# A change to a kernel

A Trainium2 kernel in Tile for eight cores. Each change is traced through the code before it is run; then its result is given, and at the end why.

## The inputs

From the reference program:

~~~python
kernel_name = 'mk_macaron_d1_jaxref_r4_3ccc56'
~~~

The reference program's inputs, by name, type and shape, before any split over the cores:

~~~text
L0_attn_x: bfloat16 [8, 512, 256]
L0_attn_wq_w: bfloat16 [256, 256]
L0_attn_wk_w: bfloat16 [256, 256]
L0_attn_wv_w: bfloat16 [256, 256]
L0_attn_q_norm_w: bfloat16 [256]
L0_attn_k_norm_w: bfloat16 [256]
L0_attn_alpha_w: bfloat16 [1, 16384]
L0_attn_theta_w: bfloat16 [1, 16384]
L0_attn_eta_w: bfloat16 [1, 16384]
L0_attn_mem_w0: bfloat16 [512, 256]
L0_attn_mem_w1: bfloat16 [256, 512]
L0_attn_mem_ln_w: bfloat16 [256]
L0_ffn_router_w: bfloat16 [256, 8]
L0_ffn_router_b: bfloat16 [8]
L0_ffn_sw1: bfloat16 [256, 512]
L0_ffn_sb1: bfloat16 [512]
L0_ffn_sw2: bfloat16 [512, 256]
L0_ffn_sb2: bfloat16 [256]
L0_ffn_rw1: bfloat16 [8, 256, 512]
L0_ffn_rb1: bfloat16 [8, 512]
L0_ffn_rw2: bfloat16 [8, 512, 256]
L0_ffn_rb2: bfloat16 [8, 256]
~~~

## The kernel

This version passes the check below. Parts that the changes do not touch are left out, as marked.

~~~python
from concourse import mybir
from concourse.masks import make_identity
BF = mybir.dt.bfloat16
F32 = mybir.dt.float32
I32 = mybir.dt.int32
ALU = mybir.AluOpType
ACT = mybir.ActivationFunctionType
AX = mybir.AxisListType.X
G8 = [list(range(8))]
AXES = ("core_a", "core_b", "hbm")
NCH = 8
NKA, NEA, NFILL = 8, 5, 5
MAGIC = 1585592812.0 + 30000.0
RP, RQ, RC = 3.335, 5.0016, 0.375
def input_shard_spec():
    return {
        "L0_attn_x": (AXES, None, None),
        "L0_attn_mem_w0": (AXES, None),
        "L0_attn_mem_w1": (None, AXES),
    }
def kernel(tc, ins, outs):
    nc = tc.nc
    out = outs[0]
    I = lambda n: ins["L0_" + n][:]
    V, S, P, T = nc.vector, nc.scalar, nc.gpsimd, nc.tensor
    with nc.allow_low_precision(reason="per-partition partial sums rounded once to bf16"), tc.sbuf_pool(name="const", bufs=1) as cp, tc.sbuf_pool(name="wk", bufs=1) as wk, \
            tc.sbuf_pool(name="wk2", bufs=2) as wk2, tc.sbuf_pool(name="sm", bufs=2) as sm, \
            tc.psum_pool(name="ps", bufs=1) as pp:
        UPT = ["hps", "ysum"]
        def ct(shape, dt, name):
            return cp.tile(shape, dt, name=name)
        X0 = ct([128, 4, 256], BF, "X0")
        nc.sync.dma_start(out=X0[:], in_=I("attn_x")[0].rearrange("(j p) d -> p j d", p=128))
        warm = ct([128, 1], F32, "warm")
        V.memset(warm[:], 0.0)
# ... lines 36 to 38 left out
        rbr = ct([1, 8], BF, "rbr")
        nc.sync.dma_start(out=rbr[:], in_=I("ffn_router_b").unsqueeze(0))
        b1raw = ct([36, 128], BF, "b1raw")
        b2 = ct([9, 256], BF, "b2")
        nc.sync.dma_start(out=b1raw[0:32], in_=I("ffn_rb1").rearrange("e (m p) -> (e m) p", p=128))
        nc.sync.dma_start(out=b1raw[32:36], in_=I("ffn_sb1").rearrange("(m p) -> m p", p=128))
        nc.sync.dma_start(out=b2[0:8], in_=I("ffn_rb2"))
        nc.sync.dma_start(out=b2[8:9], in_=I("ffn_sb2").unsqueeze(0))
        w1 = [ct([128, 2, 512], BF, f"w1_{e}") for e in range(9)]
        w2 = [ct([128, 4, 256], BF, f"w2_{e}") for e in range(9)]
        wraw = {nm: ct([128, 2, 256], BF, f"w{nm}raw") for nm in ("q", "k", "v")}
        m0raw = ct([64, 256], BF, "m0raw")
        m1raw = ct([128, 2, 64], BF, "m1raw")
        aw = ct([128, 3, 256], BF, "aw")
        nraw = ct([1, 2, 256], BF, "nraw")
        lnraw = ct([2, 128], BF, "lnraw")
        def load_w(nm):
            nc.sync.dma_start(out=wraw[nm][:], in_=I(f"attn_w{nm}_w").rearrange("(k p) h -> p k h", p=128))
        for e in range(9):
            s1 = I("ffn_rw1")[e] if e < 8 else I("ffn_sw1")
# ... lines 59 to 64 left out
            if e == 6:
                nc.sync.dma_start(out=nraw[:, 0, :], in_=I("attn_q_norm_w").unsqueeze(0))
                nc.sync.dma_start(out=nraw[:, 1, :], in_=I("attn_k_norm_w").unsqueeze(0))
                nc.sync.dma_start(out=lnraw[:], in_=I("attn_mem_ln_w").rearrange("(k p) -> k p", p=128))
                nc.sync.dma_start(out=m0raw[:], in_=I("attn_mem_w0"))
                nc.sync.dma_start(out=m1raw[:], in_=I("attn_mem_w1").rearrange("(k p) h -> p k h", p=128))
        for i, nm in enumerate(("alpha", "eta", "theta")):
            for h in range(2):
                nc.sync.dma_start(out=aw[64 * h:64 * h + 64, i, :], in_=I(f"attn_{nm}_w")[0].rearrange("(n d) -> n d", d=256))
        load_w("q")
        ident = ct([128, 128], BF, "ident")
# ... lines 76 to 92 left out
        def rsq(dst, src, scale, eps, n):
            tmp = sm.tile([128, n], F32, name=f"rsq{n}")
            V.tensor_scalar(out=tmp[:], in0=src, scalar1=scale, scalar2=eps, op0=ALU.mult, op1=ALU.add)
            P.tensor_tensor(out=dst, in0=tmp[:], in1=mhalf[:].broadcast_to((128, n)), op=ALU.pow)
        class Cyc:
            def __init__(self, tags):
                self.tags, self.i = tags, 0
            def __call__(self, shape, dt, name):
                self.i += 1
                return pp.tile(shape, dt, name=name, tag=self.tags[self.i % len(self.tags)])
        pro_up, pro_dn = Cyc(["bu0", "bu1", "hps"]), Cyc(["ysum"])
        k0_ps, k1_ps = Cyc(["misc"]), Cyc(["yp0"])
        def tp(dst, src, k, m, q=pro_dn):
            t_ = q([128, 512], BF, "tpp")
            T.transpose(t_[0:m, 0:k], src, ident[0:k, 0:k])
            V.tensor_copy(dst, t_[0:m, 0:k])
        b1 = ct([128, 36], F32, "b1")
        wT = {nm: ct([128, 2, 256], BF, f"w{nm}T") for nm in ("q", "k", "v")}
        lnM = ct([128, 2], F32, "lnM0")
        nbc = ct([128, 2, 256], F32, "nbc")
        Wb = wk2.tile([128, 512], BF, name="Wb")
        M = wk2.tile([128, 512], F32, name="M")
        def prep_w(nm):
            for a in range(2):
                t_ = pro_dn([128, 256], BF, "tpp")
                for b in range(2):
                    T.transpose(t_[:, 128 * b:128 * b + 128], wraw[nm][:, b, 128 * a:128 * a + 128], ident[:])
                V.tensor_copy(wT[nm][:, a, :], t_[:])
        def prep_misc():
            tp(lnM[:], lnraw[:], 2, 128)
            nps = pro_dn([128, 512], F32, "nps")
            T.matmul(nps[:], lhsT=ones1[:], rhs=nraw[:].rearrange("o a d -> o (a d)"), start=True, stop=True)
            V.tensor_copy(nbc[:].rearrange("p a d -> p (a d)"), nps[:])
        def prep_mem():
            for k in range(2):
                tp(Wb[:, 64 * k:64 * k + 64], m0raw[:, 128 * k:128 * k + 128], 64, 128)
                dupw = sm.tile([128, 2, 64], BF, name="dupw")
                P.tensor_copy(dupw[:], m1raw[:, k, :].unsqueeze(1).broadcast_to((128, 2, 64)))
                tp(Wb[:, 256 + 128 * k:384 + 128 * k], dupw[:].rearrange("p a b -> p (a b)"), 128, 128)
            P.tensor_copy(Wb[:, 128:256], m1raw[:].rearrange("p a b -> p (a b)"))
            P.tensor_copy(M[:], Wb[:])
        xTs = ct([128, 4, 2, 128], BF, "xTs")
        wE = [ct([128, 9], F32, f"wE{j}") for j in range(4)]
        def ln_a(X):
            st = sm.tile([128, 6], F32, name="st")
            V.bn_stats(out=st[:], in_=X)
            mv = sm.tile([128, 2], F32, name="mv")
            V.bn_aggr(out=mv[:], in_=st[:])
            rstd = sm.tile([128, 1], F32, name="rstd")
            rsq(rstd[:], mv[:, 1:2], 1.0, 1e-5, 1)
            return mv, rstd
        def ln_b(X, mv, rstd):
            nmr = sm.tile([128, 1], F32, name="nmr")
            V.scalar_tensor_tensor(out=nmr[:], in0=mv[:, 0:1], scalar=-1.0, in1=rstd[:], op0=ALU.mult, op1=ALU.mult)
            hi = sm.tile([128, 256], BF, name="hi")
            V.tensor_scalar(out=hi[:], in0=X, scalar1=rstd[:], scalar2=nmr[:], op0=ALU.mult, op1=ALU.add)
            return nmr, hi
        def pre(j, X, acc, up, dn, tail=False, fast=False):
# ... lines 151 to 153 left out
            xf = wk.tile([128, 256], F32, name="xf")
            lo = wk.tile([128, 256], BF, name="lo")
# ... lines 156 to 170 left out
            xl = wk.tile([128, 2, 128], BF, name="xl")
# ... lines 172 to 176 left out
            for k in range(2):
                T.matmul(lgp[:], lhsT=xl[:, k, :], rhs=rw[:, k, :], start=False, stop=False)
            T.matmul(lgp[:], lhsT=ones1[:], rhs=rbr[:], start=False, stop=True)
            yield
            lg = sm.tile([128, 8], F32, name="lg")
            V.tensor_copy(lg[:], lgp[:])
            mx = sm.tile([128, 8], F32, name="mx")
            V.max(out=mx[:], in_=lg[:])
            d = sm.tile([128, 8], F32, name="d")
            V.tensor_scalar(out=d[:], in0=lg[:], scalar1=mx[:, 0:1], scalar2=None, op0=ALU.subtract)
            yield
            th = sm.tile([128, 8], F32, name="th")
            S.activation(th[:], d[:], ACT.Tanh, scale=0.5)
            yield
            den = sm.tile([128, 8], F32, name="den")
            V.tensor_scalar(out=den[:], in0=th[:], scalar1=-1.0, scalar2=1.0, op0=ALU.mult, op1=ALU.add)
            V.reciprocal(den[:], den[:])
            ex = sm.tile([128, 8], F32, name="ex")
            V.scalar_tensor_tensor(out=ex[:], in0=th[:], scalar=1.0, in1=den[:], op0=ALU.add, op1=ALU.mult)
            sme = sm.tile([128, 1], F32, name="sme")
            V.reduce_sum(out=sme[:], in_=ex[:], axis=AX)
# ... lines 198 to 202 left out
            wb = sm.tile([128, 9], BF, name="wb")
# ... lines 204 to 207 left out
            wTs = sm.tile([9, 128], BF, name="wTs")
            V.tensor_copy(wTs[:], wTp[0:9, :])
            yield
            bp = dn([128, 256], F32, "bp")
            T.matmul(bp[:], lhsT=wTs[:], rhs=b2[:], start=True, stop=True)
            V.tensor_tensor(out=acc, in0=bp[:], in1=X, op=ALU.add)
            yield
        def up_u(j, e, up, tag):
            u_ = up([128, 4, 128], F32, "up")
            for m in range(4):
                for k in range(2):
                    T.matmul(u_[:, m, :], lhsT=w1[e][:, k, 128 * m:128 * m + 128], rhs=xTs[:, j, k, :], start=(k == 0), stop=(k == 1))
            h1 = wk2.tile([128, 4, 128], BF, name="h1", tag=tag)
            for m in range(4):
                S.activation(h1[:, m, :], u_[:, m, :], ACT.Gelu, bias=b1[:, 4 * e + m:4 * e + m + 1])
            return h1
        def dn_u(e, h1, dn):
            d_ = dn([128, 256], F32, "dn")
            for m in range(4):
                T.matmul(d_[:], lhsT=h1[:, m, :], rhs=w2[e][:, m, :], start=(m == 0), stop=(m == 3))
            return d_
        def acc_u(j, e, d_, acc, fin):
            V.scalar_tensor_tensor(out=(fin if e == 8 else acc), in0=d_[:], scalar=wE[j][:, e:e + 1], in1=acc, op0=ALU.mult, op1=ALU.add)
        def experts(j, acc, fin, up, dn, tag="h1"):
            h1 = up_u(j, 0, up, tag)
            for e in range(9):
                yield "P"
                hn = up_u(j, e + 1, up, tag) if e < 8 else None
                d_ = dn_u(e, h1, dn)
                h1 = hn
                yield "D"
                acc_u(j, e, d_, acc, fin)
        def run(g):
            for _ in g:
                pass
        nrm_all = [ct([128, 8, 2], BF, f"nrm{t}") for t in range(NCH)]
        dln_all = [ct([128, 8, 2], F32, f"dln{t}") for t in range(NCH)]
        kk_all = [ct([128, 2048], BF, f"kka{t}") for t in range(NCH)]
        kT_all = [t_[:, 0:1024].rearrange("p (k R n) -> p k R n", k=2, R=8) for t_ in kk_all]
        ktm_all = [t_[:, 1024:2048].rearrange("p (b d) -> p b d", b=4) for t_ in kk_all]
        yr = [ct([128, 8, 128], BF, f"yr{t}") for t in range(2)]
        dyT_all = [ct([128, 2, 8, 64], BF, f"dyTa{t}") for t in range(2)]
# ... lines 250 to 253 left out
        fX = [kk_all[j][:].rearrange("p (R d) -> p R d", R=8) for j in range(4)]
        shared = [t_[:] for t_ in nrm_all + dln_all + kk_all + yr + dyT_all + dytm_all + sc_all + [fW0, fW1]]
        X1 = ct([128, 4, 256], F32, "X1")
        ktm = ct([128, 4, 256], BF, "ktm")
        kTo = ct([128, 8, 2, 64], BF, "kTo")
        VK = ct([128, 8, 2, 64], F32, "VK")
# ... lines 260 to 265 left out
        with tc.collective(replica_groups=G8, shared_outs=shared, sems=70) as cc:
            semi = [0]
            def bc(dst, src, acq, **kw):
                s_ = cc.sems[semi[0]]
                semi[0] += 1
                n = cc.remote_dma_broadcast_einops(dst, src, remote_sem=s_, **kw)
                cc.wait_inc(s_, n, acquire=[acq])
            def rms_a(nm, j, dn):
                ps = dn([128, 256], F32, "pj")
                for k in range(2):
                    T.matmul(ps[:], lhsT=xn2Ts[:, j, k, :], rhs=wT[nm][:, k, :], start=(k == 0), stop=(k == 1))
                th = wk.tile([128, 256], F32, name="pth")
                S.activation(th[:], ps[:], ACT.Tanh, scale=0.5)
                return ps, th
            def rms_b(ps, th):
                u = sm.tile([128, 256], F32, name="pu_")
                V.scalar_tensor_tensor(out=u[:], in0=th[:], scalar=1.0, in1=ps[:], op0=ALU.add, op1=ALU.mult)
                return u
            def rms_c(u):
                ms = sm.tile([128, 1], F32, name="ms")
                jk = wk.tile([128, 256], BF, name="junk")
                S.activation(jk[:], u[:], ACT.Square, accum_out=ms[:])
                return ms
            def rms_d(ms):
                r = sm.tile([128, 1], F32, name="pr")
                rsq(r[:], ms[:], 1.0 / 256, 4e-6, 1)
                return r
            def rms_e(widx, r, u, dst):
                V.scalar_tensor_tensor(out=dst, in0=u[:], scalar=r[:], in1=nbc[:, widx, :], op0=ALU.mult, op1=ALU.mult)
            def kv_block(j, up, dn):
                X = X1[:, j, :]
# ... lines 297 to 305 left out
                dots = sm.tile([128, 3], BF, name="dots")
                for i in range(3):
                    junk = sm.tile([128, 256], BF, name="junk2")
                    V.scalar_tensor_tensor(out=junk[:], in0=hi[:], scalar=1.0, in1=aw[:, i, :], op0=ALU.mult, op1=ALU.mult, accum_out=dots[:, i:i + 1])
                yield "P"
                ps, th = rms_a("k", j, dn)
                yield "XD"
                u = rms_b(ps, th)
                yield "P"
                ms = rms_c(u)
                kps = up([128, 512], F32, "kps")
                dps = kps[:, 256:262].rearrange("p (a b) -> p a b", b=3)
                for h in range(2):
                    T.matmul(dps[:, h, :], lhsT=hm[:, h, :], rhs=dots[:], start=True, stop=True)
                ps = kps[:, 0:256].rearrange("p (a b) -> p a b", b=128)
                for k in range(2):
                    for kk in range(2):
                        T.matmul(ps[:, k, :], lhsT=wT["v"][:, kk, 128 * k:128 * k + 128], rhs=xn2Ts[:, j, kk, :], start=(kk == 0), stop=(kk == 1))
                th = wk.tile([128, 2, 128], F32, name="vth")
                S.activation(th[:], ps, ACT.Tanh, scale=0.5)
                yield "XD"
                r = rms_d(ms)
                sc = sm.tile([128, 2, 3], F32, name="sc")
                V.tensor_copy(sc[:], dps)
                scs = sm.tile([128, 2, 2], F32, name="scs")
                V.tensor_copy(scs[:], sc[:, :, 0:2])
                bc(sc_all[j][:], scs[:].rearrange("p h i -> p (h i)"), sc_all[j][:], repeat="R p f -> S p R f")
                vv = wk.tile([128, 2, 128], F32, name="vv")
                V.scalar_tensor_tensor(out=vv[:], in0=th[:], scalar=1.0, in1=ps, op0=ALU.add, op1=ALU.mult)
                yield "XD"
                rms_e(1, r, u, ktm[:, j, :])
                for h in range(2):
                    t = 2 * j + h
                    bc(ktm_all[t], ktm[64 * h:64 * h + 64, j, :], ktm_all[t], repeat="R (a b) f -> S (R a) b f", sizes=dict(b=4))
                yield "P"
                t_ = up([128, 2, 128], BF, "tpk")
                for k in range(2):
                    T.transpose(t_[:, k, :], ktm[:, j, 128 * k:128 * k + 128], ident[:])
                S.copy(kTo[:, 2 * j:2 * j + 2].rearrange("p c k n -> p k c n"), t_[:].rearrange("p k (c n) -> p k c n", n=64))
                yield "XD"
                for h in range(2):
                    t = 2 * j + h
                    bc(kT_all[t], kTo[:, t], kT_all[t], repeat="R p k f -> S p k R f")
                for k in range(2):
                    V.scalar_tensor_tensor(out=VK[:, 2 * j:2 * j + 2, k, :], in0=vv[:, k, :].rearrange("p (c n) -> p c n", n=64), scalar=0.5, in1=kTo[:, 2 * j:2 * j + 2, k, :], op0=ALU.mult, op1=ALU.subtract)
                done[f"k{j}T"] = True
                yield 'XD'
                be = sm.tile([128, 4], F32, name="be")
                V.reduce_sum(out=be[:], in_=sc_all[j][:].rearrange("p R c -> p c R"), axis=AX)
                yield "P"
                tht = sm.tile([128, 4], F32, name="tht")
                S.activation(tht[:], be[:], ACT.Tanh, scale=0.5 / 8)
                tht2 = sm.tile([128, 2], F32, name="tht2")
# ... lines 359 to 365 left out
            def q_block(j, up, dn):
                ps, th = rms_a("q", j, dn)
                yield "XD"
                u = rms_b(ps, th)
                yield "P"
                ms = rms_c(u)
                yield "XD"
                r = rms_d(ms)
                yield "XD"
                rms_e(0, r, u, qtm[:, j, :])
                qb = sm.tile([128, 256], BF, name="qb")
                V.tensor_copy(qb[:], qtm[:, j, :])
                yield "P"
                t_ = up([128, 2, 128], BF, "tpq")
                for k in range(2):
                    T.transpose(t_[:, k, :], qb[:, 128 * k:128 * k + 128], ident[:])
                S.copy(qT[:, j], t_[:])
                yield "XD"
                V.tensor_tensor(out=qtm[:, j, :], in0=qtm[:, j, :], in1=X1[:, j, :], op=ALU.add)
            done, cur = {}, [0]
            class Thread:
                def __init__(self, items):
                    self.items, self.g, self.kind, self.win = list(items), None, None, -1
                def pick(self):
                    if self.g is None:
                        for it in self.items:
                            if it[3] is None or done.get(it[3]):
                                self.items.remove(it)
                                self.name, self.g, self.kind, _ = it
                                return
                def ready(self, cls=None):
                    self.pick()
                    if self.g is None or ("X" in self.kind and self.win == cur[0]):
                        return False
                    return cls is None or cls in self.kind
                def step(self):
                    self.win = cur[0]
                    try:
                        self.kind = next(self.g)
                    except StopIteration:
                        done[self.name] = True
                        self.g = None
            def window():
                cur[0] += 1
            def pump(th_, cls=None, n=1):
                for _ in range(n):
                    if not th_.ready(cls):
                        return
                    th_.step()
            def finish(name, *ths):
                while not done.get(name):
                    window()
                    for th_ in ths:
                        if not done.get(name):
                            pump(th_)
            bg_up, bg_dn, bg_k = Cyc(["bu0"]), Cyc(["bd"]), Cyc(["bu1"])
            def blk(j):
                return X1[:, j, :]
            p_ps = Cyc(["misc", "yp0"])
            tp(b1[:], b1raw[:], 36, 128)
            for j in range(4):
                run(pre(j, X0[:, j, :], blk(j), p_ps, p_ps))
            run(experts(0, blk(0), blk(0), Cyc(["hps", "bu1"]), Cyc(["yp1"]), "h1"))
            prep_w("k")
            prep_w("v")
            prep_misc()
            prep_mem()
            prep_w("q")
            K0 = kv_block(0, k0_ps, k0_ps)
            for _ in range(NKA):
                next(K0)
            E1 = experts(1, blk(1), blk(1), bg_up, bg_dn, "h1b")
            for _ in range(1 + 2 * NEA):
                next(E1)
            man = tc.manual_schedule()
            man.__enter__()
            Et = Thread([("f1", E1, "P", None), ("f2", experts(2, blk(2), blk(2), bg_up, bg_dn, "h1b"), "P", "f1"), ("f3", experts(3, blk(3), blk(3), bg_up, bg_dn, "h1b"), "P", "f2")])
            kv = [kv_block(j, bg_k, bg_k) for j in range(4)]
            qb = [q_block(j, bg_k, bg_k) for j in range(4)]
            Kt = Thread([("k1", kv[1], "D", "f1"), ("k2", kv[2], "D", "f2"), ("k3", kv[3], "D", "f3"), ("q0", qb[0], "P", "f1"), ("q1", qb[1], "P", "k1"), ("q2", qb[2], "P", "k2"), ("q3", qb[3], "P", "k3")])
            while not done.get("k0T"):
                next(K0)
                pump(Et)
            for _ in range(NFILL):
                window()
                pump(Et, "D")
                pump(Et, "P")
                pump(Kt)
            run(K0)
            epsr = ct([2, 64], BF, "epsr")
            ones2b = ct([2, 128], BF, "ones2b")
            V.memset(ones2b[:], 1.0)
            eh = 1e-6
            import struct
            bits = struct.unpack("<I", struct.pack("<f", eh))[0]
# ... lines 461 to 463 left out
            E = None
            Sx = lnS = None
            clip = None
            HAs = hps = None
            def b2_(a):
                return a.unsqueeze(1).broadcast_to((128, 2, 64))
            def st64(n):
                return wk.tile([128, 64], F32, name=n)
            hot = [None]
            def heat(n):
                if done.get("f3"):
                    if hot[0] is None:
                        hot[0] = pp.tile([128, 512], F32, name="hot", tag="bu0")
                    for _ in range(n):
                        T.matmul(hot[0][:], lhsT=ident[:], rhs=w1[0][:, 0, :], start=True, stop=True)
            for t in range(NCH):
                be_ = beta[:, t:t + 1]
# ... lines 481 to 484 left out
                if t == 0:
                    hps = pp.tile([128, 512], F32, name="hps", tag="hps")
                    for h in range(2):
                        for k in range(2):
                            T.matmul(hps[64 * h:64 * h + 64, 0:256], lhsT=Wb[:, 64 * k:64 * k + 64], rhs=kTt[:, k, 4 * h:4 * h + 4, :].rearrange("p b n -> p (b n)"), start=(k == 0), stop=(k == 1))
                    Hc = hps[:, 0:256]
                else:
                    Hs = wk2.tile([128, 256], F32, name="Hs")
                    Hc = Hs[:]
                tT = wk2.tile([128, 256], F32, name="tT")
                uT = wk2.tile([128, 256], BF, name="uT")
                ysend = wk2.tile([128, 8, 2, 64], BF, name="ysend")
                hv = [slice(0, 128), slice(128, 256)]
                if t > 0:
                    clip = sm.tile([128, 1], F32, name="clip")
                    V.reciprocal(clip[:], tot[:])
                for c in hv:
                    if t > 0:
                        V.scalar_tensor_tensor(out=Hs[:, c], in0=hgp[:, c], scalar=clip[:], in1=HAs[:, c], op0=ALU.mult, op1=ALU.add)
                    S.activation(tT[:, c], Hc[:, c], ACT.Tanh, scale=0.5)
                if t > 0:
                    Wn = wk2.tile([128, 512], BF, name="Wb")
                    V.scalar_tensor_tensor(out=Wn[:, 256:512], in0=gp[:, 256:512], scalar=clip[:], in1=A[:, 256:512], op0=ALU.mult, op1=ALU.add)
                W1T = Wb if t == 0 else Wn
                yps = [pp.tile([128, 2, 256], F32, name=f"yp{h}", tag=f"yp{h}") for h in range(2)]
                for c in hv:
                    V.scalar_tensor_tensor(out=uT[:, c], in0=tT[:, c], scalar=1.0, in1=Hc[:, c], op0=ALU.add, op1=ALU.mult)
                    for h in range(2):
                        for k in range(2):
                            T.matmul(yps[h][:, k, c], lhsT=W1T[64 * h:64 * h + 64, 256 + 128 * k:384 + 128 * k], rhs=uT[64 * h:64 * h + 64, c], start=True, stop=True)
                heat(3)
                if t > 0:
                    cG = wk2.tile([128, 512], F32, name="cG")
# ... lines 518 to 525 left out
                if t > 0:
                    S.activation(cG[:, 128:512], gp[:, 128:512], ACT.Copy, scale=clip[:])
                bc(yr[t % 2][:], ysend[:].rearrange("p b k n -> p b (k n)"), yr[t % 2][:], rearrange="R p S f -> S p R f")
                window()
                pump(Et, "D")
                pump(Et, "P")
                if t in (2, 4, 6):
                    finish("k%d" % (t // 2), Kt, Et)
                if t > 0:
                    V.tensor_tensor(out=Wn[:, 0:128], in0=A[:, 0:128], in1=cG[:, 0:128], op=ALU.add)
                    lnN = sm.tile([128, 2], F32, name="lnN")
                    V.scalar_tensor_tensor(out=lnN[:], in0=red[:], scalar=clip[:], in1=lnA[:], op0=ALU.mult, op1=ALU.add)
                    lnSn = sm.tile([128, 2], F32, name="lnSn")
                    if E is None:
                        V.tensor_scalar(out=lnSn[:], in0=red[:], scalar1=clip[:], scalar2=None, op0=ALU.mult)
                    else:
                        V.scalar_tensor_tensor(out=lnSn[:], in0=red[:], scalar=clip[:], in1=lnE[:], op0=ALU.mult, op1=ALU.add)
                    lnS, Wb, lnM = lnSn, Wn, lnN
                hps2 = pp.tile([128, 512], F32, name="hps2", tag="hps")
                Hp = hps2[:, 0:256]
                kv = kTt.rearrange("p k R (a b) -> p k b (R a)", b=4)
                for b in range(4):
                    for k in range(2):
                        T.matmul(hps2[:, 64 * b:64 * b + 64], lhsT=kv[:, k, b], rhs=Wb[:, 64 * k:64 * k + 64], start=(k == 0), stop=(k == 1))
                sps = pp.tile([128, 512], F32, name="sps", tag="misc")
                sps3 = pp.tile([128, 512], F32, name="sps3", tag="yp1")
                S1, S2, S3 = sps[:, 0:64], sps3[:, 64:128], sps3[:, 0:64]
                T.matmul(S1, lhsT=ones2b[:], rhs=epsr[:], start=True, stop=False)
                t2 = wk2.tile([128, 256], F32, name="t2")
                S.activation(t2[:], Hp, ACT.Tanh, scale=0.5)
                Hsb = wk2.tile([128, 256], F32, name="Hsb")
                S.copy(Hsb[:], Hp)
                cln = sm.tile([128, 2], F32, name="cln")
                V.tensor_scalar(out=cln[:], in0=lnM[:], scalar1=ct_, scalar2=None, op0=ALU.mult)
                L2 = sm.tile([128, 2], F32, name="L2")
                V.tensor_tensor(out=L2[:], in0=cln[:], in1=lnM[:], op=ALU.mult)
                ncln = sm.tile([128, 2], F32, name="ncln")
                V.tensor_scalar(out=ncln[:], in0=cln[:], scalar1=-1.0, scalar2=None, op0=ALU.mult)
                LA = wk.tile([128, 2, 64], F32, name="LA")
                L2b = wk.tile([128, 2, 128], BF, name="L2b")
                cVK = wk.tile([128, 2, 64], F32, name="cVK")
# ... lines 567 to 569 left out
                if t > 0:
                    Mn = wk2.tile([128, 512], F32, name="M")
# ... lines 572 to 574 left out
                    else:
                        Sn = wk2.tile([128, 512], F32, name="Sn")
# ... lines 577 to 579 left out
                window()
                pump(Et, 'D')
                sg = wk2.tile([128, 256], F32, name="sg")
                V.tensor_scalar(out=sg[:], in0=t2[:], scalar1=0.5, scalar2=0.5, op0=ALU.mult, op1=ALU.add)
                htm = wk2.tile([128, 4, 2, 64], BF, name="htm")
# ... lines 585 to 587 left out
                window()
                pump(Kt, "D")
                ysum = pp.tile([128, 512], F32, name="ysum", tag="ysum")
                for r_ in range(8):
                    T.matmul(ysum[:, 0:128], lhsT=ident[:], rhs=yr[t % 2][:, r_, :], start=(r_ == 0), stop=(r_ == 7))
                yv = ysum[:, 0:128].rearrange("p (k n) -> p k n", k=2)
                y2 = wk.tile([128, 2, 64], BF, name="y2")
                S.activation(y2[:], yv, ACT.Square)
                lay = wk.tile([128, 2, 64], BF, name="lay")
                V.tensor_tensor(out=lay[:], in0=LA[:], in1=yv, op=ALU.mult)
                T.matmul(S1, lhsT=onesD[:], rhs=y2[:, 0, :], start=False, stop=False)
                T.matmul(S1, lhsT=onesD[:], rhs=y2[:, 1, :], start=False, stop=True)
                for k in range(2):
                    T.matmul(S2, lhsT=L2b[:, k, :], rhs=y2[:, k, :], start=(k == 0), stop=(k == 1))
                for k in range(2):
                    T.matmul(S3, lhsT=onesD[:], rhs=lay[:, k, :], start=(k == 0), stop=(k == 1))
                L2y = wk.tile([128, 2, 64], F32, name="L2y")
# ... lines 605 to 607 left out
                window()
                pump(Et, "P")
                pump(Kt, "P")
                heat(7)
                z0, q1, q2, q3, r = map(st64, ("z0", "q1", "q2", "q3", "r"))
                p_, r2, q_, r3, t_ = map(st64, ("p_", "r2", "q_", "r3", "t_"))
                u1 = wk.tile([128, 2, 64], F32, name="u1")
                u2 = wk.tile([128, 2, 64], F32, name="u2")
# ... lines 616 to 618 left out
                V.scalar_tensor_tensor(out=q3[:], in0=q2[:], scalar=RP, in1=q2[:], op0=ALU.add, op1=ALU.mult)
                V.scalar_tensor_tensor(out=r[:], in0=q3[:], scalar=RQ, in1=z0[:], op0=ALU.add, op1=ALU.mult)
                V.tensor_tensor(out=r2[:], in0=r[:], in1=r[:], op=ALU.mult)
                V.tensor_tensor(out=p_[:], in0=r[:], in1=S2, op=ALU.mult)
                P.tensor_tensor(out=u2[:], in0=LA[:], in1=b2_(r[:]), op=ALU.mult)
                V.tensor_tensor(out=r3[:], in0=r2[:], in1=r[:], op=ALU.mult)
                V.tensor_tensor(out=q_[:], in0=p_[:], in1=S3, op=ALU.subtract)
                V.tensor_tensor(out=u1[:], in0=L2y[:], in1=b2_(r2[:]), op=ALU.mult)
                V.tensor_tensor(out=t_[:], in0=q_[:], in1=r3[:], op=ALU.mult)
                V.tensor_tensor(out=u1[:], in0=u2[:], in1=u1[:], op=ALU.subtract)
                v_ = wk.tile([128, 2, 64], F32, name="v_")
                V.tensor_tensor(out=v_[:], in0=b2_(t_[:]), in1=yv, op=ALU.mult)
                dyT = wk.tile([128, 2, 64], BF, name="dyT")
                V.tensor_tensor(out=dyT[:], in0=v_[:], in1=u1[:], op=ALU.add)
                dva, dma = dyT_all[t % 2], dytm_all[t % 2]
                bc(dva[:], dyT[:], dva[:], repeat="R p k f -> S p k R f")
                tpd = pp.tile([128, 512], BF, name="tpd", tag="misc")
                for k in range(2):
                    T.transpose(tpd[0:64, 128 * k:128 * k + 128], dyT[:, k, :], ident[:])
                dytm = wk.tile([64, 256], BF, name="dytm")
                S.copy(dytm[:], tpd[0:64, 0:256])
                bc(dma[:], dytm[:], dma[:], repeat="R (a b) f -> S (R a) b f", sizes=dict(b=4))
                a_ = wk2.tile([128, 4, 64], F32, name="a_")
                V.scalar_tensor_tensor(out=a_[:], in0=sgv, scalar=1.0, in1=htm[:, :, 0, :], op0=ALU.subtract, op1=ALU.mult)
                ds = wk2.tile([128, 4, 64], F32, name="ds")
                P.tensor_tensor(out=ds[:], in0=sgv, in1=a_[:], op=ALU.subtract)
                P.tensor_copy(htm[:, :, 1, :], htm[:, :, 0, :])
                window()
                pump(Et, "D")
                pump(Et, "P")
                pump(Kt, None, 2)
                heat(2)
                yh = wk.tile([128, 2, 64], F32, name="yh")
                V.tensor_tensor(out=yh[:], in0=b2_(r[:]), in1=yv, op=ALU.mult)
                dsend = sm.tile([128, 2], F32, name="dsend")
                e1 = wk.tile([128, 2, 64], F32, name="e1")
                for k in range(2):
                    V.scalar_tensor_tensor(out=e1[:, k, :], in0=yh[:, k, :], scalar=ncln[:, k:k + 1], in1=cVK[:, k, :], op0=ALU.mult, op1=ALU.add)
                for k in range(2):
                    e2 = wk.tile([128, 64], F32, name="e2")
                    V.scalar_tensor_tensor(out=e2[:], in0=e1[:, k, :], scalar=1.0, in1=yh[:, k, :], op0=ALU.mult, op1=ALU.mult, accum_out=dsend[:, k:k + 1])
                bc(dln_all[t][:], dsend[:], dln_all[t][:], repeat="R p f -> S p R f")
                if t > 0:
                    E = wk.tile([128, 512], F32, name="E")
                    S.activation(E[:], Sx[:], ACT.Copy, scale=et_)
                dhp = pp.tile([128, 2, 256], F32, name="dhp", tag="yp0")
                dh = dhp[:, 0, :].rearrange("p (b n) -> p b n", n=64)
                dv = dva[:].rearrange("p k R (a b) -> p k b (R a)", b=4)
                for b in range(4):
                    for k in range(2):
                        T.matmul(dh[:, b, :], lhsT=dv[:, k, b], rhs=Wb[:, 128 + 64 * k:192 + 64 * k], start=(k == 0), stop=(k == 1))
                dH = wk2.tile([128, 4, 64], BF, name="dH")
                V.tensor_tensor(out=dH[:], in0=dh, in1=ds[:], op=ALU.mult)
                gp = pp.tile([128, 512], F32, name="gp", tag="ysum")
                nsend = sm.tile([128, 2], BF, name="nsend")
                g0 = pp.tile([128, 512], F32, name="g0", tag="misc")
                tps = g0[:, 128:145]
                jk = wk2.tile([128, 256], BF, name="gjunk")
# ... lines 677 to 685 left out
                red = sm.tile([128, 2], F32, name="red")
                V.reduce_sum(out=red[:], in_=dln_all[t][:].rearrange("p R c -> p c R"), axis=AX)
                dq = sm.tile([128, 1], BF, name="dq")
                dqj = sm.tile([128, 2], F32, name="dqj")
                V.scalar_tensor_tensor(out=dqj[:], in0=red[:], scalar=1.0, in1=red[:], op0=ALU.mult, op1=ALU.mult, accum_out=dq[:])
                A = wk2.tile([128, 512], F32, name="A")
# ... lines 692 to 695 left out
                heat(1)
                if not last:
                    Gb = wk2.tile([128, 128], BF, name="Gb")
                    S.copy(Gb[:], g0[:, 0:128])
                T.matmul(tps[:, 16:17], lhsT=onesb[:], rhs=dq[:], start=True, stop=True)
                if not last:
                    if t in (1, 3, 5):
                        finish("k%dT" % (t // 2 + 1), Kt, Et)
                    kTn = kT_all[t + 1]
                    hps = pp.tile([128, 512], F32, name="hps", tag="hps")
                    def hmm(src, dst):
                        for h in range(2):
                            for k in range(2):
                                T.matmul(dst[64 * h:64 * h + 64, :], lhsT=src[:, 64 * k:64 * k + 64], rhs=kTn[:, k, 4 * h:4 * h + 4, :].rearrange("p b n -> p (b n)"), start=(k == 0), stop=(k == 1))
                if not last:
                    Ab = wk2.tile([128, 128], BF, name="Ab")
                    V.tensor_copy(Ab[:], A[:, 0:128])
                    hmm(Ab, hps[:, 0:256])
                    HAs = wk2.tile([128, 256], F32, name="HAs")
                    S.copy(HAs[:], hps[:, 0:256])
                T.matmul(tps[:, 0:16], lhsT=onesb[:], rhs=nrm_all[t][:].rearrange("p R c -> p (R c)"), start=True, stop=True)
                if not last:
                    hgp = pp.tile([128, 256], F32, name="hgp", tag="yp1")
# ... lines 719 to 721 left out
                lnA = sm.tile([128, 2], F32, name="lnA")
                if t == 0:
                    E = lnE = None
                    V.tensor_scalar(out=lnA[:], in0=lnM[:], scalar1=be_, scalar2=None, op0=ALU.mult)
                else:
                    lnE = sm.tile([128, 2], F32, name="lnE")
                    V.tensor_scalar(out=lnE[:], in0=lnS[:], scalar1=et_, scalar2=None, op0=ALU.mult)
                    V.scalar_tensor_tensor(out=lnA[:], in0=lnM[:], scalar=be_, in1=lnE[:], op0=ALU.mult, op1=ALU.add)
                window()
                pump(Et, "D")
                pump(Et, "P")
                pump(Kt, None, 2)
                heat(4)
                tot = sm.tile([128, 1], F32, name="tot")
# ... lines 736 to 738 left out
            Wn = wk2.tile([128, 512], BF, name="Wb")
            clip = sm.tile([128, 1], F32, name="clip")
# ... lines 741 to 743 left out
            lnN = sm.tile([128, 2], F32, name="lnN")
            V.scalar_tensor_tensor(out=lnN[:], in0=red[:], scalar=clip[:], in1=lnA[:], op0=ALU.mult, op1=ALU.add)
            Wb, lnM = Wn, lnN
            bc(fW0[:], Wb[:, 0:128].rearrange("p (k n) -> p k n", k=2), fW0[:], repeat="R p k f -> S p k R f")
            bc(fW1[:], Wb[0:64, 256:512], fW1[:], repeat="R (a b) f -> S (R a) b f", sizes=dict(b=4))
            for n_ in range(4):
                finish("q%d" % n_, Kt, Et)
            man.__exit__(None, None, None)
            w0v = fW0[:].rearrange("p k R (a b) -> p k b (R a)", b=4)
            t_up, t_dn = Cyc(["bu0", "bu1"]), Cyc(["bd", "yp1"])
            r_all = Cyc(["misc", "ysum", "hps", "yp0"])
            X2 = qtm
            def read(j, r_ps):
# ... lines 757 to 760 left out
                th = wk2.tile([128, 4, 128], F32, name="qth")
                S.activation(th[:], hp[:], ACT.Tanh, scale=0.5)
                yield
                uq = wk2.tile([128, 4, 128], BF, name="uq")
                V.scalar_tensor_tensor(out=uq[:], in0=th[:], scalar=1.0, in1=hp[:], op0=ALU.add, op1=ALU.mult)
                yq = r_ps([128, 256], F32, "yq")
                for b in range(4):
                    T.matmul(yq[:], lhsT=uq[:, b, :], rhs=fW1[:, b, :], start=(b == 0), stop=(b == 3))
                yield
                jk = wk.tile([128, 256], BF, name="junk")
                ms = sm.tile([128, 1], F32, name="ms")
# ... lines 772 to 779 left out
                yield
                yield from pre(j, X2[:, j, :], blk(j), r_ps, r_ps, j == 0, j == 0)
            rd = [read(j, r_all) for j in range(4)]
            next(rd[0])
            lnd = wk.tile([128, 2, 128], F32, name="lnd")
            lnp = pp.tile([128, 512], F32, name="lnp", tag="misc")
# ... lines 786 to 788 left out
            lnb = wk.tile([128, 256], F32, name="lnb")
# ... lines 790 to 792 left out
            for j in range(4):
                xo = sm.tile([128, 256], BF, name="xo")
# ... lines 795 to 806 left out
~~~

## The check

Each version is built for the chip and then run in the instruction-level simulator with its race detector on. The run must end, and the outputs must be finite and agree with the reference within bounds. A version can fail by a data race, a semaphore race, a deadlock, NaN or inf, wrong values, a read of memory that it has not written, or a refusal by the build. The simulator fills memory that was never written with NaN and refuses most reads of bytes that still belong to an earlier tile. Tile gives a tile its slot at its first write; tiles of one tag take their slots in the order in which the code first writes them, while other ready work may be reordered; a deadlock over slots is found when the kernel is built.

## Change 1, to the kernel above

~~~diff
--- before.py
+++ after.py
@@ -112,25 +112,25 @@
         nbc = ct([128, 2, 256], F32, "nbc")
         Wb = wk2.tile([128, 512], BF, name="Wb")
         M = wk2.tile([128, 512], F32, name="M")
-        def prep_w(nm):
-            for a in range(2):
-                t_ = pro_dn([128, 256], BF, "tpp")
+        def prep_w(nm, a, q):
+            if True:
+                t_ = q([128, 256], BF, "tpp")
                 for b in range(2):
                     T.transpose(t_[:, 128 * b:128 * b + 128], wraw[nm][:, b, 128 * a:128 * a + 128], ident[:])
                 V.tensor_copy(wT[nm][:, a, :], t_[:])
-        def prep_misc():
-            tp(lnM[:], lnraw[:], 2, 128)
-            nps = pro_dn([128, 512], F32, "nps")
+        def prep_misc(q):
+            tp(lnM[:], lnraw[:], 2, 128, q)
+            nps = q([128, 512], F32, "nps")
             T.matmul(nps[:], lhsT=ones1[:], rhs=nraw[:].rearrange("o a d -> o (a d)"), start=True, stop=True)
             V.tensor_copy(nbc[:].rearrange("p a d -> p (a d)"), nps[:])
-        def prep_mem():
-            for k in range(2):
-                tp(Wb[:, 64 * k:64 * k + 64], m0raw[:, 128 * k:128 * k + 128], 64, 128)
-                dupw = sm.tile([128, 2, 64], BF, name="dupw")
-                P.tensor_copy(dupw[:], m1raw[:, k, :].unsqueeze(1).broadcast_to((128, 2, 64)))
-                tp(Wb[:, 256 + 128 * k:384 + 128 * k], dupw[:].rearrange("p a b -> p (a b)"), 128, 128)
-            P.tensor_copy(Wb[:, 128:256], m1raw[:].rearrange("p a b -> p (a b)"))
-            P.tensor_copy(M[:], Wb[:])
+        def prep_mem(k, q):
+            tp(Wb[:, 64 * k:64 * k + 64], m0raw[:, 128 * k:128 * k + 128], 64, 128, q)
+            dupw = sm.tile([128, 2, 64], BF, name="dupw")
+            P.tensor_copy(dupw[:], m1raw[:, k, :].unsqueeze(1).broadcast_to((128, 2, 64)))
+            tp(Wb[:, 256 + 128 * k:384 + 128 * k], dupw[:].rearrange("p a b -> p (a b)"), 128, 128, q)
+            if k == 1:
+                P.tensor_copy(Wb[:, 128:256], m1raw[:].rearrange("p a b -> p (a b)"))
+                P.tensor_copy(M[:], Wb[:])
         xTs = ct([128, 4, 2, 128], BF, "xTs")
         wE = [ct([128, 9], F32, f"wE{j}") for j in range(4)]
         def ln_a(X):
@@ -274,7 +274,7 @@
                 ps = dn([128, 256], F32, "pj")
                 for k in range(2):
                     T.matmul(ps[:], lhsT=xn2Ts[:, j, k, :], rhs=wT[nm][:, k, :], start=(k == 0), stop=(k == 1))
-                th = wk.tile([128, 256], F32, name="pth")
+                th = wk2.tile([128, 256], F32, name="pth")
                 S.activation(th[:], ps[:], ACT.Tanh, scale=0.5)
                 return ps, th
             def rms_b(ps, th):
@@ -321,7 +321,7 @@
                 for k in range(2):
                     for kk in range(2):
                         T.matmul(ps[:, k, :], lhsT=wT["v"][:, kk, 128 * k:128 * k + 128], rhs=xn2Ts[:, j, kk, :], start=(kk == 0), stop=(kk == 1))
-                th = wk.tile([128, 2, 128], F32, name="vth")
+                th = wk2.tile([128, 2, 128], F32, name="vth")
                 S.activation(th[:], ps, ACT.Tanh, scale=0.5)
                 yield "XD"
                 r = rms_d(ms)
@@ -330,13 +330,14 @@
                 scs = sm.tile([128, 2, 2], F32, name="scs")
                 V.tensor_copy(scs[:], sc[:, :, 0:2])
                 bc(sc_all[j][:], scs[:].rearrange("p h i -> p (h i)"), sc_all[j][:], repeat="R p f -> S p R f")
-                vv = wk.tile([128, 2, 128], F32, name="vv")
+                vv = wk2.tile([128, 2, 128], F32, name="vv")
                 V.scalar_tensor_tensor(out=vv[:], in0=th[:], scalar=1.0, in1=ps, op0=ALU.add, op1=ALU.mult)
                 yield "XD"
                 rms_e(1, r, u, ktm[:, j, :])
-                for h in range(2):
+                def send_tm(h):
                     t = 2 * j + h
                     bc(ktm_all[t], ktm[64 * h:64 * h + 64, j, :], ktm_all[t], repeat="R (a b) f -> S (R a) b f", sizes=dict(b=4))
+                send_tm(0)
                 yield "P"
                 t_ = up([128, 2, 128], BF, "tpk")
                 for k in range(2):
@@ -346,6 +347,7 @@
                 for h in range(2):
                     t = 2 * j + h
                     bc(kT_all[t], kTo[:, t], kT_all[t], repeat="R p k f -> S p k R f")
+                send_tm(1)
                 for k in range(2):
                     V.scalar_tensor_tensor(out=VK[:, 2 * j:2 * j + 2, k, :], in0=vv[:, k, :].rearrange("p (c n) -> p c n", n=64), scalar=0.5, in1=kTo[:, 2 * j:2 * j + 2, k, :], op0=ALU.mult, op1=ALU.subtract)
                 done[f"k{j}T"] = True
@@ -423,35 +425,62 @@
                 return X1[:, j, :]
             p_ps = Cyc(["misc", "yp0"])
             tp(b1[:], b1raw[:], 36, 128)
-            for j in range(4):
+            for j in range(2):
                 run(pre(j, X0[:, j, :], blk(j), p_ps, p_ps))
-            run(experts(0, blk(0), blk(0), Cyc(["hps", "bu1"]), Cyc(["yp1"]), "h1"))
-            prep_w("k")
-            prep_w("v")
-            prep_misc()
-            prep_mem()
-            prep_w("q")
-            K0 = kv_block(0, k0_ps, k0_ps)
-            for _ in range(NKA):
-                next(K0)
-            E1 = experts(1, blk(1), blk(1), bg_up, bg_dn, "h1b")
-            for _ in range(1 + 2 * NEA):
-                next(E1)
             man = tc.manual_schedule()
             man.__enter__()
-            Et = Thread([("f1", E1, "P", None), ("f2", experts(2, blk(2), blk(2), bg_up, bg_dn, "h1b"), "P", "f1"), ("f3", experts(3, blk(3), blk(3), bg_up, bg_dn, "h1b"), "P", "f2")])
-            kv = [kv_block(j, bg_k, bg_k) for j in range(4)]
+            def more():
+                for j in (2, 3):
+                    q_ = Cyc(["misc"])
+                    yield from pre(j, X0[:, j, :], blk(j), q_, q_)
+                q_ = Cyc(["misc"])
+                for nm in "kv":
+                    for a in range(2):
+                        prep_w(nm, a, q_)
+                        yield
+                prep_misc(q_)
+                yield
+                prep_mem(0, q_)
+                yield
+                prep_mem(1, q_)
+                yield
+                for a in range(2):
+                    prep_w("q", a, q_)
+                    yield
+            Mt = more()
+            def pm(n=1):
+                for _ in range(n):
+                    next(Mt, None)
+            Ea = Thread([("f0", experts(0, blk(0), blk(0), Cyc(["bu0"]), Cyc(["bd"]), "h1"), "P", None)])
+            Eb = Thread([("f1", experts(1, blk(1), blk(1), Cyc(["bu1"]), Cyc(["yp1"]), "h1b"), "P", None)])
+            Ec = Thread([("f2", experts(2, blk(2), blk(2), Cyc(["hps"]), Cyc(["ysum"]), "h1"), "P", None)])
+            pump(Ea)
+            pump(Eb)
+            for e in range(9):
+                pump(Ea)
+                pm()
+                pump(Ea)
+                pm(e >= 5)
+                pump(Eb)
+                pm()
+                pump(Eb)
+            kv = [kv_block(0, Cyc(["bu0"]), Cyc(["bu0"])), kv_block(1, Cyc(["bu1"]), Cyc(["bu1"])), kv_block(2, bg_k, bg_k), kv_block(3, bg_k, bg_k)]
             qb = [q_block(j, bg_k, bg_k) for j in range(4)]
-            Kt = Thread([("k1", kv[1], "D", "f1"), ("k2", kv[2], "D", "f2"), ("k3", kv[3], "D", "f3"), ("q0", qb[0], "P", "f1"), ("q1", qb[1], "P", "k1"), ("q2", qb[2], "P", "k2"), ("q3", qb[3], "P", "k3")])
-            while not done.get("k0T"):
-                next(K0)
-                pump(Et)
-            for _ in range(NFILL):
+            K0, K1 = Thread([("k0", kv[0], "D", None)]), Thread([("k1", kv[1], "D", None)])
+            Et = Thread([("f3", experts(3, blk(3), blk(3), bg_up, bg_dn, "h1b"), "P", None)])
+            Kt = Thread([("k2", kv[2], "D", None), ("k3", kv[3], "D", "f3"), ("q0", qb[0], "P", None), ("q1", qb[1], "P", None), ("q2", qb[2], "P", "k2"), ("q3", qb[3], "P", "k3")])
+            while not (done.get("k0T") and done.get("k1T")):
                 window()
-                pump(Et, "D")
-                pump(Et, "P")
-                pump(Kt)
-            run(K0)
+                if not done.get("k0T"):
+                    pump(K0)
+                pump(Ec)
+                if not done.get("k1T"):
+                    pump(K1)
+                pm(1)
+            pm(20)
+            while not done.get("f2"):
+                pump(Ec)
+            finish("k0", K0)
             epsr = ct([2, 64], BF, "epsr")
             ones2b = ct([2, 128], BF, "ones2b")
             V.memset(ones2b[:], 1.0)
@@ -489,9 +518,9 @@
                             T.matmul(hps[64 * h:64 * h + 64, 0:256], lhsT=Wb[:, 64 * k:64 * k + 64], rhs=kTt[:, k, 4 * h:4 * h + 4, :].rearrange("p b n -> p (b n)"), start=(k == 0), stop=(k == 1))
                     Hc = hps[:, 0:256]
                 else:
-                    Hs = wk2.tile([128, 256], F32, name="Hs")
+                    Hs = wk.tile([128, 256], F32, name="Hs")
                     Hc = Hs[:]
-                tT = wk2.tile([128, 256], F32, name="tT")
+                tT = wk.tile([128, 256], F32, name="tT")
                 uT = wk2.tile([128, 256], BF, name="uT")
                 ysend = wk2.tile([128, 8, 2, 64], BF, name="ysend")
                 hv = [slice(0, 128), slice(128, 256)]
@@ -529,7 +558,9 @@
                 window()
                 pump(Et, "D")
                 pump(Et, "P")
-                if t in (2, 4, 6):
+                if t == 1:
+                    finish("k1", K1)
+                if t in (4, 6):
                     finish("k%d" % (t // 2), Kt, Et)
                 if t > 0:
                     V.tensor_tensor(out=Wn[:, 0:128], in0=A[:, 0:128], in1=cG[:, 0:128], op=ALU.add)
@@ -699,7 +730,7 @@
                     S.copy(Gb[:], g0[:, 0:128])
                 T.matmul(tps[:, 16:17], lhsT=onesb[:], rhs=dq[:], start=True, stop=True)
                 if not last:
-                    if t in (1, 3, 5):
+                    if t in (3, 5):
                         finish("k%dT" % (t // 2 + 1), Kt, Et)
                     kTn = kT_all[t + 1]
                     hps = pp.tile([128, 512], F32, name="hps", tag="hps")
~~~

### Trace

1. Hunks in order.
   - `prep_w`, `prep_misc` and `prep_mem` become single steps and take their PSUM cycler as `q`.
   - `pth`, `vth` and `vv` move from `wk` (one slot) to `wk2` (two).
   - `send_tm(0)` keeps its place; `send_tm(1)` moves behind the two kT broadcasts.
   - Only `pre(0)` and `pre(1)` run up front, and `manual_schedule` is entered there. Generator `more()` carries `pre(2)`, `pre(3)` and the preparation on tag `misc`.
   - Threads Ea (bu0, bd), Eb (bu1, yp1) and Ec (hps, ysum) run experts 0 to 2. K0 (bu0) and K1 (bu1) are interleaved.
   - `Hs` and `tT` drop to one slot.
   - `finish("k1", K1)` comes at t == 1, and the k1T finish at t == 1 goes.

2. Expert trips. The first `pump(Ea)` runs `up_u(0)` and yields "P". For e = 0, one pump does `up_u(1)` and `dn_u(0)`, the next does `acc_u(0)` and returns to "P". For e = 4 the same pair handles expert 4. For e = 8, `hn` is None, `dn_u(8)` runs, then `acc_u(8)` ends the generator and sets `done["f0"]`. That is 1 + 18 pumps, exactly what the code gives Ea and Eb. So X1[0] and X1[1] are final before K0 or K1 starts.

3. Do the expert slots close on themselves? Tag h1 has two slots: `up_u(e+1)` is written while h1 of e is live, and `dn_u(e)` then frees the older one. Ec reuses h1 only after Ea has ended. h1b is used by Eb, then by f3. Single `bu0` is read by Gelu for e before the matmuls of e+1, and `bd` is read by `acc_u` before the next `dn_u`. Every release is traced before the next first write, so no cycle forms here.

4. PSUM tags during the first phase: bu0, bd, bu1, yp1 for Ea and Eb, `misc` for `more()`, hps and ysum for Ec. Eight tags are eight banks in all, and the Trainium skill's PSUM page gives eight per partition. No two concurrent threads share a tag, so no bank is touched by two live tiles. K0 takes bu0 after Ea ends, K1 takes bu1 after Eb ends.

5. Does `pre` survive one tag instead of the pair misc, yp0? It needs that at most one PSUM tile be open at a time. Printed: `lgp` ends with `T.matmul(lgp[:], lhsT=ones1[:], ...stop=True)` and is emptied by `V.tensor_copy(lg[:], lgp[:])`; `wTp` is copied to `wTs` before `bp` is written. The allocation of `lgp` against the transposes into `xl` is in lines left out. The visible tail is serial; the part before it cannot be settled here.

6. Steps of `more()`. For e = 0 to 4 there are two `pm` calls (`pm(e >= 5)` is `range(False)`, empty); for e = 5 to 8 there are three. The total is 10 + 12 = 22. Is `pre(2)` finished before Ec reads `xTs[:, 2]`? `pre` has five printed yields and more in left-out lines. Twenty-two steps cover both calls at eleven yields each. Ec needs only `pre(2)`, so it has a wide allowance.

7. Is `wT["k"]` written before K0 reads it? Iteration i pumps K0 before its own `pm(1)`. The printed part puts the dots step after at least the left-out opening, then `rms_a("k")`, and V weights two steps later, then `rms_e` with `nbc` two steps after that. If `rms_a` is K0's step s, 22 + s − 1 steps of `more()` precede it. The k weights need two steps beyond the two `pre` calls. With three yields in the nine hidden opening lines, s is 5 and 26 steps precede, leaving room for 24 steps of `pre`. V has 28 available against `pre` + 4, and `nbc` has 30 against `pre` + 5. The allowances grow in the right direction, but the first depends on hidden yields.

8. K0 and K1 interleaved. Each `window()` lets both step once. K0 writes pth, K1 writes pth in the same iteration, then K0's `rms_b` reads its own: two live tiles, two slots in `wk2`. The same holds for vth and for vv, live until VK is written. In `sm`, `u`, `r`, `ms`, `dots` and `sc` have one live tile per block, two slots. `junk` has one slot and no later reader. Inside one block `pj`, `kps` and `tpk` follow each other on a single tag: `u` reads pj before kps is written, and `sc` and `vv` read kps before tpk.

9. K1 is left suspended after `done["k1T"]`. `sc` may still be read in the hidden tail. k2's `sc` then takes the slot that K0's frees, because `finish("k0", K0)` has run. At most two remain live until t == 1. Nothing visible is open on bu1 then, so k2 may take it. Whether lines 359 to 365 use `up` is not shown.

10. Consumers of block 1. `kTn = kT_all[2]` at t = 1 needs k1T, set by the while loop. `beta[:, 2:3]` is first used in trip t = 2, and `finish("k1", K1)` precedes it in trip 1. q0 and q1 have no dependency name but stand behind k2 and k3 when those are pickable; `xn2Ts` and X1 of blocks 0 and 1 precede, and so do the q weights, since `pm(20)` drains `more()`.

11. Semaphores. Each `bc` takes a fresh `cc.sems[semi[0]]`. A kv block still makes five calls, four blocks twenty, so the count against 70 does not grow. All cores run the same trace order, so indexes agree. `send_tm(1)` still precedes the end of its block, and its source `ktm` in `const` is not rewritten for that j.

12. Does starting f3 on bu0 collide with K0? `finish("k0", K0)` completes before the chunk loop pumps Et, and f2 is drained before `hps` at t = 0 and `ysum` are written. X1[3] comes from `pre(3)`, drained by `pm(20)`. No overlap is left.

13. `Wb`, `M` and `lnM` are now written under `pm`: `prep_mem(0)`, then `prep_mem(1)` with the copy into `M` last, after all of `Wb`. `Hs` and `tT` with one slot are read by Tanh and by `uT` in the same trip; the next trip's first write comes after those reads in trace order. Space: three added 1 KiB slots less two is +1 KiB per partition, small, and the total cannot be formed.

14. Weighing: no fault follows from the printed lines. The riskiest access is K0's read of `wT["k"]`; the line that covers it is `pm(1)` in the while loop with 22 steps before it, subject to hidden yields. Second is `pre` on the single tag `misc`, where a nested PSUM tile would deadlock the build. The forecast is that this version passes.

Verdict before the run: it passes the check (chance of passing: 74 in 100).

### Result

The version passed the check.

## Why change 1 passed

A near version deadlocked:

~~~text
concourse.bass_interp.DeadlockException: Deadlock detected!
Tile vv_1113 (needed by I-1114, InstTensorScalarPtr from kernel.py::334) is waiting for a slot of tag 'vv' (without tag= or offset=, a tile's tag is its name) of pool 'wk' (bufs=1); all of that tag's slots are held by vv_1082.
If the tiles on a line above must be live at the same time, raise bufs= for their tag or give some of them another tag.
Core 0, ins I-1115, InstTensorScalarPtr from kernel.py::294 deadlocked waiting for instruction I-1114, InstTensorScalarPtr from kernel.py::334 to start in instruction I-1115
[cut]
~~~

From that version to this one:

~~~diff
--- before.py
+++ after.py
@@ -275,5 +275,5 @@
                 for k in range(2):
                     T.matmul(ps[:], lhsT=xn2Ts[:, j, k, :], rhs=wT[nm][:, k, :], start=(k == 0), stop=(k == 1))
-                th = wk.tile([128, 256], F32, name="pth")
+                th = wk2.tile([128, 256], F32, name="pth")
                 S.activation(th[:], ps[:], ACT.Tanh, scale=0.5)
                 return ps, th
@@ -322,5 +322,5 @@
                     for kk in range(2):
                         T.matmul(ps[:, k, :], lhsT=wT["v"][:, kk, 128 * k:128 * k + 128], rhs=xn2Ts[:, j, kk, :], start=(kk == 0), stop=(kk == 1))
-                th = wk.tile([128, 2, 128], F32, name="vth")
+                th = wk2.tile([128, 2, 128], F32, name="vth")
                 S.activation(th[:], ps, ACT.Tanh, scale=0.5)
                 yield "XD"
@@ -331,5 +331,5 @@
                 V.tensor_copy(scs[:], sc[:, :, 0:2])
                 bc(sc_all[j][:], scs[:].rearrange("p h i -> p (h i)"), sc_all[j][:], repeat="R p f -> S p R f")
-                vv = wk.tile([128, 2, 128], F32, name="vv")
+                vv = wk2.tile([128, 2, 128], F32, name="vv")
                 V.scalar_tensor_tensor(out=vv[:], in0=th[:], scalar=1.0, in1=ps, op0=ALU.add, op1=ALU.mult)
                 yield "XD"
@@ -519,7 +519,7 @@
                     Hc = hps[:, 0:256]
                 else:
-                    Hs = wk2.tile([128, 256], F32, name="Hs")
+                    Hs = wk.tile([128, 256], F32, name="Hs")
                     Hc = Hs[:]
-                tT = wk2.tile([128, 256], F32, name="tT")
+                tT = wk.tile([128, 256], F32, name="tT")
                 uT = wk2.tile([128, 256], BF, name="uT")
                 ysend = wk2.tile([128, 8, 2, 64], BF, name="ysend")
~~~

The place where the change can break is running `K0` and `K1` in lockstep: each `window()` of the while loop pumps both once. `vv` is first written one step after the kps matmuls and last read three steps later, by the `VK[:, 2 * j:2 * j + 2, k, :]` write. `K1` therefore writes its own `vv` in the iteration in which `K0` writes its, with both still needed.

`vv = wk2.tile([128, 2, 128], F32, name="vv")` gives two slots, one per block. `k2` writes `vv` only after the loop, when both blocks have passed VK.

The near version kept `vv` in `wk`. Its message names pool 'wk' (bufs=1), with vv_1113 waiting on a slot held by vv_1082. Only `kv_block` makes `vv`, and `Kt` is first pumped after the loop, so these are K1's and K0's tiles. The message has I-1115 wait for I-1114 to start, so V keeps the order of the code under `manual_schedule`, and K0's VK write, which would free the slot, stands behind I-1114. I-1115, at line 294 an `rms_e` write and likely K0's, is the first instruction that the message shows stuck behind it. The message names `vv` alone; it does not show whether `pth` and `vth` needed a second slot too.

The deciding rule comes from the message and from Tile's slot handling: a tile waits until a slot of its tag is free. In the starting kernel one slot was enough: the `while not done.get("k0T")` loop carried K0 past VK before `Kt` was first pumped, and k1 to k3 then ran one after another in that thread. A slot deadlock found at the build gives no program for a chip.

The trace in hindsight. The forecast was right. Step 8 decided it, with "The same holds for vth and for vv, live until VK is written". Step 7's "The allowances grow" is loose: by its own numbers the room left for `pre` is 24, 24 and 25 steps. The other recounts agree: 1 + 18 pumps, 10 + 12 = 22 steps of `more()`, five printed `bc` calls per block, +1 KiB.

Steps 5, 6, 7 and 9 rested on left-out lines, and step 7's s = 5 was a guess. Steps 10 and 12 state flatly that `pm(20)` drains `more()`, which also depends on the hidden yields of `pre`. The pass settles for this run that weights and `nbc` come in time, that `pre` fits on `misc`, and that K1's hidden tail is harmless.

Step 8 did not list `hi`, which `pre` may also use while K0 and K1 hold theirs. The printed lines do not show whether that happens; this run did not deadlock on it.

To carry over. When blocks that ran one after another are interleaved under a fixed schedule, count for each tag the tiles live between first write and last read across all interleaved blocks. Compare that with `bufs`, above all where the releasing read sits later on the same engine as the waiting write.
